# A change to a kernel

A Trainium2 kernel in Tile for eight cores. Each change is traced through the code before it is run; then its result is given, and at the end why.

## The inputs

From the reference program:

~~~python
kernel_name = 'mk_flamingo_gated_d1_seqx_r8_9eaa69'
~~~

The reference program's inputs, by name, type and shape, before any split over the cores:

~~~text
x: bfloat16 [64, 64, 256]
ctx_2048: bfloat16 [64, 64, 256]
g_xattn: bfloat16 [1]
g_ffn: bfloat16 [1]
L0_ffn_gate_w: bfloat16 [32, 256]
L0_ffn_bias_corr: bfloat16 [32]
L0_ffn_up_w: bfloat16 [32, 128, 256]
L0_ffn_down_w: bfloat16 [32, 256, 128]
L0_ffn_shared_up_w: bfloat16 [512, 256]
L0_ffn_shared_down_w: bfloat16 [256, 512]
~~~

## The kernel

This version passes the check below.

~~~python
import numpy as np
import ml_dtypes
import concourse.bass as bass
import concourse.tile as tile
from concourse import mybir
AF = mybir.ActivationFunctionType
ALU = mybir.AluOpType
AX = mybir.AxisListType
F32, BF16, F16, F32R = mybir.dt.float32, mybir.dt.bfloat16, mybir.dt.float16, mybir.dt.float32r
CORES = ("core_a", "core_b", "hbm")
GROUPS = [list(range(8))]
BIG = 1.0e30
LOW = -3.0e38
EPS = 1e-5
NA, NB = 24, 8
def input_shard_spec():
    return {
        "L0_ffn_up_w": (CORES, None, None),
        "L0_ffn_down_w": (CORES, None, None),
        "L0_ffn_shared_up_w": (CORES, None),
        "L0_ffn_shared_down_w": (CORES, None),
    }
def _tables():
    bf = ml_dtypes.bfloat16
    p = np.arange(128)
    ident = np.eye(128, dtype=np.float32)
    tri = ((p[:, None] // 64 == p[None, :] // 64) & (p[:, None] < p[None, :])).astype(np.float32)
    bsel = np.zeros((128, 4, 8), np.float32)
    for j in range(4):
        for h in range(2):
            bsel[h * 64:(h + 1) * 64, j, 2 * j + h] = 1.0
    early = np.zeros((8, 64, 4, 128), np.float32)
    for r in range(8):
        for rp in range(8):
            for ip in range(8):
                for j in range(4):
                    for h in range(2):
                        if 8 * ip + rp < 8 * (2 * j + h) + r:
                            early[r, rp * 8 + ip, j, h * 64:(h + 1) * 64] = 1.0
    cb = np.concatenate([ident, tri, bsel.reshape(128, 32)], axis=1).astype(bf)
    isb = p < 32
    lst = np.zeros((128, 128 + 136 + 5), np.float32)
    lst[:, 0:128] = (isb[:, None] == isb[None, :]) & (p[:, None] < p[None, :])
    lst[:, 128:264] = -1
    lst[~isb, 128:224] = np.arange(96)
    lst[isb, 228:260] = np.arange(32)
    lst[:, 264] = (p % 32) * 512
    lst[:, 265] = (p // 32) * 128
    lst[:, 266] = np.maximum(p // 32 - 1, 0) * 512
    lst[:, 267] = ~isb
    lst[:, 268] = isb
    return cb, ident, early.reshape(8, 64, 512).astype(bf), lst.astype(bf)
def kernel(tc: tile.TileContext, ins: dict, outs: list) -> None:
    nc = tc.nc
    out = outs[0]
    x, ctx = ins["x"], ins["ctx_2048"]
    cb_np, id_np, early_np, lst_np = _tables()
    cb_d = nc.inline_tensor(cb_np, name="t_cb")
    id_d = nc.inline_tensor(id_np, name="t_id")
    early_d = nc.inline_tensor(early_np, name="t_early")
    lst_d = nc.inline_tensor(lst_np, name="t_lst")
    pid = nc.partition_id()
    with tc.sbuf_pool(name="const", bufs=1) as cp, tc.sbuf_pool(name="work", bufs=1) as wp, \
            tc.sbuf_pool(name="rot", bufs=2) as rp:
        xt = wp.tile([128, 4, 256], BF16, name="xt")
        kt = wp.tile([128, 4, 256], BF16, name="kt")
        xv = x.rearrange("(j h r) s d -> r h s j d", r=8, h=2)
        kv = ctx.rearrange("(j h r) s d -> r h s j d", r=8, h=2)
        for h in range(2):
            nc.sync.dma_start(out=xt[h * 64:(h + 1) * 64], in_=xv[bass.ds(pid, 1), h].rearrange("o s j d -> (o s) j d"))
        warm = cp.tile([128, 1], F32, name="warm")
        nc.gpsimd.memset(warm[:], 0.0)
        with tc.manual_schedule(engines={mybir.EngineType.Activation}):
            nc.scalar.activation(warm[:], warm[:], AF.Sigmoid)
            for h in range(2):
                nc.scalar.dma_start(out=kt[h * 64:(h + 1) * 64], in_=kv[bass.ds(pid, 1), h].rearrange("o s j d -> (o s) j d"))
        cb = cp.tile([128, 288], BF16, name="cb")
        nc.sync.dma_start(out=cb[:], in_=cb_d[:, :])
        g2 = cp.tile([128, 2], BF16, name="g2")
        nc.scalar.dma_start(out=g2[:, 0:1], in_=ins["g_xattn"][:].unsqueeze(0).to_broadcast([128, 1]))
        nc.scalar.dma_start(out=g2[:, 1:2], in_=ins["g_ffn"][:].unsqueeze(0).to_broadcast([128, 1]))
        bias = cp.tile([128, 32], BF16, name="bias")
        nc.gpsimd.dma_start(out=bias[:], in_=ins["L0_ffn_bias_corr"][:].unsqueeze(0).to_broadcast([128, 32]))
        dnn = wp.tile([128, 4, 2, 128], BF16, name="dnn")
        nc.sync.dma_start(out=dnn[:].rearrange("p e c h -> p (e c) h"), in_=ins["L0_ffn_down_w"].rearrange("e (c p) h -> p (e c) h", p=128))
        upn = wp.tile([128, 4, 256], BF16, name="upn")
        nc.sync.dma_start(out=upn[:], in_=ins["L0_ffn_up_w"].rearrange("e h d -> h e d"))
        sun = wp.tile([64, 256], BF16, name="sun")
        nc.sync.dma_start(out=sun[:], in_=ins["L0_ffn_shared_up_w"][:, :])
        sdn = wp.tile([32, 512], BF16, name="sdn")
        nc.sync.dma_start(out=sdn[:], in_=ins["L0_ffn_shared_down_w"][:, :])
        gtn = cp.tile([32, 256], BF16, name="gtn")
        nc.sync.dma_start(out=gtn[:], in_=ins["L0_ffn_gate_w"][:, :])
        idf = cp.tile([128, 128], F32, name="idf")
        nc.sync.dma_start(out=idf[:], in_=id_d[:, :])
        early = cp.tile([64, 4, 128], BF16, name="early")
        nc.sync.dma_start(out=early[:], in_=early_d[bass.ds(pid, 1)].rearrange("o p (j t) -> (o p) j t", j=4))
        lst = cp.tile([128, 269], BF16, name="lst")
        nc.sync.dma_start(out=lst[:], in_=lst_d[:, :])
        ident, tri = cb[:, 0:128], cb[:, 128:256]
        mhalf = cp.tile([128, 4], F32, name="mhalf")
        nc.gpsimd.memset(mhalf[:], -0.5)
        onec = cp.tile([128, 1], F16, name="onec")
        nc.gpsimd.memset(onec[:], 1.0)
        zero = cp.tile([1, 256], BF16, name="zero")
        nc.gpsimd.memset(zero[:], 0.0)
        gs = wp.tile([128, 4, 12], F32, name="gs")
        nc.gpsimd.memset(gs[:], LOW)
        msk = wp.tile([128, 4, 36], F32, name="msk")
        nc.gpsimd.memset(msk[:], LOW)
        v8 = wp.tile([128, 4, 2, 8], F32, name="v8")
        nc.gpsimd.memset(v8[:], LOW)
        v8b = wp.tile([128, 4, 2, 8], F32, name="v8b")
        nc.gpsimd.memset(v8b[:], LOW)
        vT = wp.tile([128, 4, 2, 2, 128], F32R, name="vT")
        nc.vector.memset(vT[:].bitcast(F32), 0.0)
        idh = cp.tile([128, 128], F16, name="idh")
        tg = cp.tile([128, 2], F32, name="tg")
        tgh = cp.tile([128, 1], F32, name="tgh")
        pay = wp.tile([128, 2048], BF16, name="pay")
        pays = wp.tile([128, 256], BF16, name="pays")
        wall = wp.tile([128, 8, 2048], BF16, name="wall")
        wsu = wp.tile([128, 2, 8, 64], BF16, name="wsu")
        wsd = wp.tile([128, 8, 128], BF16, name="wsd")
        gT = cp.tile([128, 2, 32], F32, name="gT")
        k32 = wp.tile([128, 4, 256], F32R, name="k32")
        x2 = wp.tile([128, 4, 256], F32, name="x2")
        xnT = wp.tile([128, 2, 512], F16, name="xnT")
        xnTf = wp.tile([128, 2, 512], F32, name="xnTf")
        sc = wp.tile([128, 4, 32], F32, name="sc")
        scc = wp.tile([128, 4, 32], F32, name="scc")
        mk = wp.tile([128, 4, 32], BF16, name="mk")
        pr = wp.tile([128, 32, 6], F32, name="pr")
        rep = wp.tile([128, 4, 12], F32, name="rep")
        rep2 = wp.tile([128, 4, 36], F32, name="rep2")
        gm = wp.tile([128, 4, 8], F32, name="gm")
        qh = wp.tile([128, 4, 256], F32R, name="qh")
        xp = wp.tile([128, 4, 256], F32, name="xp")
        def moments(src, j0, j1, tag):
            n = j1 - j0
            st = rp.tile([128, n, 6], F32, tag="st" + tag, name="st")
            mv = rp.tile([128, n, 2], F32, tag="mv" + tag, name="mv")
            for j in range(n):
                nc.vector.bn_stats(out=st[:, j], in_=src[:, j0 + j])
                nc.vector.bn_aggr(out=mv[:, j], in_=st[:, j])
            ve = rp.tile([128, n], F32, tag="ve" + tag, name="ve")
            nc.vector.tensor_scalar(out=ve[:], in0=mv[:, :, 1], scalar1=EPS, scalar2=None, op0=ALU.add)
            rs = rp.tile([128, n], F32, tag="rs" + tag, name="rs")
            nc.gpsimd.tensor_tensor(out=rs[:], in0=ve[:], in1=mhalf[:, 0:n], op=ALU.pow)
            return n, tag, mv, rs
        def shift(m):
            n, tag, mv, rs = m
            nb = rp.tile([128, n], F32, tag="nb" + tag, name="nb")
            nc.vector.scalar_tensor_tensor(out=nb[:], in0=mv[:, :, 0], scalar=-1.0, in1=rs[:], op0=ALU.mult, op1=ALU.mult)
            return rs, nb
        def route(j0, j1, part=None):
            n = j1 - j0
            js = slice(j0, j1)
            if part != 1:
                route_groups(j0, j1, n, js)
            if part != 0:
                route_experts(j0, j1, n, js)
        def route_groups(j0, j1, n, js):
            nc.vector.tensor_tensor(out=scc[:, js], in0=sc[:, js], in1=bias[:].unsqueeze(1).to_broadcast([128, n, 32]), op=ALU.add)
            sg = scc[:, js].rearrange("p j (g f) -> p (j g) f", f=4)
            pj = pr[:, j0 * 8:j1 * 8]
            nc.vector.tensor_tensor(out=pj[:, :, 0:3], in0=sg[:, :, 0:3], in1=sg[:, :, 1:4], op=ALU.add)
            nc.vector.tensor_tensor(out=pj[:, :, 3:5], in0=sg[:, :, 0:2], in1=sg[:, :, 2:4], op=ALU.add)
            nc.vector.tensor_tensor(out=pj[:, :, 5:6], in0=sg[:, :, 0:1], in1=sg[:, :, 3:4], op=ALU.add)
            nc.vector.tensor_reduce(out=gs[:, js, 0:8], in_=pj.rearrange("p (j g) c -> p j g c", j=n), axis=AX.X, op=ALU.max)
            for j in range(j0, j1):
                nc.vector.max(out=v8[:, j, 0], in_=gs[:, j, 0:8])
        def route_experts(j0, j1, n, js):
            for j in range(j0, j1):
                nc.vector.match_replace(out=rep[:, j], in_to_replace=v8[:, j, :, 0:4], in_values=gs[:, j], imm_value=BIG)
            nc.vector.tensor_scalar(out=gm[:, js], in0=rep[:, js, 0:8], scalar1=BIG, scalar2=None, op0=ALU.is_equal)
            nc.vector.tensor_tensor(out=msk[:, js, 0:32].rearrange("p j (g f) -> p j g f", f=4), in0=scc[:, js].rearrange("p j (g f) -> p j g f", f=4),
                                    in1=gm[:, js].unsqueeze(3).to_broadcast([128, n, 8, 4]), op=ALU.mult)
            for j in range(j0, j1):
                nc.vector.max(out=v8b[:, j, 0], in_=msk[:, j, 0:32])
            for j in range(j0, j1):
                nc.vector.match_replace(out=rep2[:, j], in_to_replace=v8b[:, j, :, 0:4], in_values=msk[:, j], imm_value=BIG)
            nc.vector.tensor_scalar(out=mk[:, js], in0=rep2[:, js, 0:32], scalar1=BIG, scalar2=None, op0=ALU.is_equal)
        with tc.psum_pool(name="pst", bufs=2) as pst, tc.psum_pool(name="pss", bufs=2) as pss, \
                tc.psum_pool(name="pso", bufs=2) as pso:
            vsum = wp.tile([128, 4], F32, name="vsum")
            vs = wp.tile([128, 4], F32, name="vs")
            m2s = []
            def inputs():
                m0 = moments(xt, 0, 1, "a")
                m1 = moments(xt, 1, 2, "b")
                for j in range(4):
                    nc.scalar.activation(k32[:, j], kt[:, j], AF.Copy, accum_out=vsum[:, j:j + 1])
                pv = pst.tile([128, 4, 2, 128], BF16, tag="pt", name="pv")
                for j in range(4):
                    for nt in range(2):
                        nc.tensor.transpose(pv[:, j, nt], kt[:, j, nt * 128:(nt + 1) * 128], ident)
                rs0, nb0 = shift(m0)
                nc.vector.tensor_scalar(out=qh[:, 0], in0=xt[:, 0], scalar1=rs0[:], scalar2=nb0[:], op0=ALU.mult, op1=ALU.add)
                rs1, nb1 = shift(m1)
                nc.vector.tensor_scalar(out=qh[:, 1], in0=xt[:, 1], scalar1=rs1[:], scalar2=nb1[:], op0=ALU.mult, op1=ALU.add)
                m2 = moments(xt, 2, 4, "d")
                for h in range(2):
                    hp_ = slice(h * 64, (h + 1) * 64)
                    nc.scalar.copy(out=vT[:, :, :, h, hp_], in_=pv[:, :, :, hp_])
                nc.scalar.activation(tg[:], g2[:], AF.Tanh)
                m2s.append(shift(m2))
                nc.vector.tensor_scalar(out=tgh[:], in0=tg[:, 0:1], scalar1=0.5, scalar2=None, op0=ALU.mult)
                nc.vector.tensor_scalar(out=vs[:], in0=vsum[:], scalar1=tgh[:], scalar2=None, op0=ALU.mult)
            def queries():
                rs2, nb2 = m2s[0]
                for j in range(2, 4):
                    nc.gpsimd.tensor_scalar(out=qh[:, j], in0=xt[:, j], scalar1=rs2[:, j - 2:j - 1], scalar2=nb2[:, j - 2:j - 1], op0=ALU.mult, op1=ALU.add)
            def residual(js):
                for j in js:
                    nc.gpsimd.tensor_scalar(out=xp[:, j], in0=xt[:, j], scalar1=1.0, scalar2=vs[:, j:j + 1], op0=ALU.mult, op1=ALU.add)
            def small_weights():
                pw = pst.tile([128, 1024], BF16, tag="pt", name="pw")
                for kk in range(2):
                    nc.tensor.transpose(pw[:, kk * 64:(kk + 1) * 64], sun[:, kk * 128:(kk + 1) * 128], ident[0:64, 0:64])
                for c in range(4):
                    nc.tensor.transpose(pw[:, 128 + c * 32:160 + c * 32], sdn[:, c * 128:(c + 1) * 128], ident[0:32, 0:32])
                for kk in range(2):
                    nc.tensor.transpose(pw[:, 256 + kk * 32:288 + kk * 32], gtn[:, kk * 128:(kk + 1) * 128], ident[0:32, 0:32])
                nc.scalar.copy(out=pays[:], in_=pw[:, 0:256])
                nc.vector.tensor_copy(out=gT[:].rearrange("p a b -> p (a b)"), in_=pw[:, 256:320])
            def expert_weights(half):
                pw = pst.tile([128, 2, 4, 128], BF16, tag="pt", name="pw")
                for q in range(2):
                    e = half * 2 + q
                    for kk in range(2):
                        nc.tensor.transpose(pw[:, q, kk], upn[:, e, kk * 128:(kk + 1) * 128], ident)
                    for dd in range(2):
                        nc.tensor.transpose(pw[:, q, 2 + dd], dnn[:, e, dd], ident)
                nc.vector.tensor_copy(out=pay[:, half * 1024:(half + 1) * 1024], in_=pw[:].rearrange("p a b c -> p (a b c)"))
            def spread():
                parts = ((wsu[:], pays[:, 0:128].rearrange("p (k c) -> p k c", k=2), "R p k c -> S p k R c"),
                         (wsd[:], pays[:, 128:256], "R p f -> S p R f"), (wall[:], pay[:], "R p f -> S p R f"))
                with tc.collective(replica_groups=GROUPS, shared_outs=[d for d, _, _ in parts], sems=3, stream="w") as cc:
                    incs = [cc.remote_dma_broadcast_einops(d, v, remote_sem=sem, repeat=pat) for (d, v, pat), sem in zip(parts, cc.sems)]
                    for (d, _, _), sem, inc in zip(parts, cc.sems, incs):
                        cc.wait_inc(sem, inc, acquire=[d])
            ths, lns = {}, {}
            def score(j):
                th = ths[j] = rp.tile([128, 2, 512], F32R, tag="th", bufs=3, name="th")
                for h in range(2):
                    ps = pss.tile([128, 2, 256], F32, tag="ps", name="ps")
                    hp_ = slice(h * 64, (h + 1) * 64)
                    for nt in range(2):
                        nc.tensor.matmul(ps[:, nt], lhsT=qh[hp_, j, nt * 128:(nt + 1) * 128], rhs=k32[hp_, j], start=True, stop=True)
                    nc.scalar.activation(th[:, h], ps[:].rearrange("p a b -> p (a b)"), AF.Tanh, scale=0.0625)
            def mix(j):
                po = pso.tile([128, 256], F32, tag="po", name="po")
                for h in range(2):
                    for nt in range(2):
                        nc.tensor.matmul(po[:], lhsT=vT[:, j, nt, h], rhs=ths[j][:, h, nt * 256:(nt + 1) * 256], start=(h + nt == 0), stop=(h + nt == 2))
                nc.vector.scalar_tensor_tensor(out=x2[:, j], in0=po[:], scalar=tgh[:], in1=xp[:, j], op0=ALU.mult, op1=ALU.add)
                lns[j] = moments(x2, j, j + 1, "c")
            xns = {}
            def norm(j):
                rs, nb = shift(lns[j])
                xns[j] = rp.tile([128, 256], F32, tag="xn", name="xn")
                nc.scalar.activation(xns[j][:], x2[:, j], AF.Identity, bias=nb[:], scale=rs[:])
            def flip(j):
                px = pxs[j] = pst.tile([128, 3, 128], F32, tag="px", name="px")
                for kk in range(2):
                    nc.tensor.transpose(px[:, kk], xns[j][:, kk * 128:(kk + 1) * 128], idf[:])
            def flipped(j):
                nc.scalar.copy(out=xnTf[:, :, j * 128:(j + 1) * 128], in_=pxs[j][:, 0:2])
            def logits(j):
                for kk in range(2):
                    nc.tensor.matmul(pxs[j][:, 2, 0:32], lhsT=xnTf[:, kk, j * 128:(j + 1) * 128], rhs=gT[:, kk], start=(kk == 0), stop=(kk == 1))
            def gate(j):
                nc.scalar.activation(sc[:, j], pxs[j][:, 2, 0:32], AF.Sigmoid)
            def cast(j):
                nc.gpsimd.tensor_copy(out=xnT[:, :, j * 128:(j + 1) * 128], in_=xnTf[:, :, j * 128:(j + 1) * 128])
            pxs = {}
            E = mybir.EngineType
            with tc.manual_schedule(engines={E.PE, E.Activation, E.DVE, E.Pool}):
                inputs()
                score(0)
                residual((0,))
                queries()
                score(1)
                expert_weights(0)
                mix(0)
                expert_weights(1)
                small_weights()
                spread()
                score(2)
                norm(0)
                residual((1, 2, 3))
                mix(1)
                score(3)
                flip(0)
                mix(2)
                flipped(0)
                norm(1)
                mix(3)
                logits(0)
                flip(1)
                gate(0)
                flipped(1)
                norm(2)
                logits(1)
                flip(2)
                gate(1)
                flipped(2)
                route(0, 1, 0)
                norm(3)
                route(0, 1, 1)
                logits(2)
                flip(3)
                gate(2)
                flipped(3)
                logits(3)
                gate(3)
                for j in range(4):
                    cast(j)
                route(1, 3)
                route(3, 4)
        with tc.psum_pool(name="pacc", bufs=1) as pa, tc.psum_pool(name="ph", bufs=2) as ph, \
                tc.sbuf_pool(name="ob", bufs=1) as ob:
            acc0 = pa.tile([128, 512], F32, name="acc0")
            accA = pa.tile([128, 3, 512], F32, name="accA")
            acc = [acc0[:, 0:256]] + [accA[:, j, 0:256] for j in range(3)]
            pool_order = tc.manual_schedule(engines={E.Pool, E.PE})
            pool_order.__enter__()
            nc.gpsimd.tensor_copy(out=idh[:], in_=idf[:])
            pc = ph.tile([8, 32], F32, tag="w", name="pc")
            for j in range(4):
                nc.tensor.matmul(pc[:], lhsT=cb[:, 256 + j * 8:264 + j * 8], rhs=mk[:, j], start=(j == 0), stop=(j == 3))
            cnt = wp.tile([8, 32], BF16, name="cnt")
            nc.vector.tensor_copy(out=cnt[:], in_=pc[:])
            call = wp.tile([64, 32], BF16, name="call")
            with tc.collective(replica_groups=GROUPS, shared_outs=[call[:]], sems=1, stream="c") as cc:
                (recv,) = cc.sems
                inc = cc.remote_dma_broadcast_einops(call[:], cnt[:], remote_sem=recv, repeat="R p c -> S (R p) c")
                cc.wait_inc(recv, inc, acquire=[call[:]])
            pool_order.__exit__(None, None, None)
            wsuf = wsu[:].rearrange("p k r c -> p k (r c)")
            for c in range(4):
                hps = ph.tile([128, 512], F32, tag="h", name="hps")
                for kk in range(2):
                    nc.tensor.matmul(hps[:], lhsT=wsuf[:, kk, c * 128:(c + 1) * 128], rhs=xnT[:, kk], start=(kk == 0), stop=(kk == 1))
                r = rp.tile([128, 512], BF16, tag="r", name="r")
                nc.scalar.activation(r[:], hps[:], AF.Relu)
                g = rp.tile([128, 512], BF16, tag="g", name="g")
                nc.scalar.activation(g[:], r[:], AF.Square)
                for j in range(4):
                    nc.tensor.matmul(acc[j], lhsT=g[:, j * 128:(j + 1) * 128], rhs=wsd[:, :, c * 32:(c + 1) * 32], start=(c == 0), stop=False)
            sm = wp.tile([128, 4, 32], F32, name="sm")
            nc.vector.tensor_tensor(out=sm[:], in0=mk[:], in1=sc[:], op=ALU.mult)
            ssum = wp.tile([128, 4], F32, name="ssum")
            nc.vector.tensor_reduce(out=ssum[:], in_=sm[:], axis=AX.X, op=ALU.add)
            nc.vector.tensor_scalar(out=ssum[:], in0=ssum[:], scalar1=1e-20, scalar2=None, op0=ALU.add)
            rinv = wp.tile([128, 4], F32, name="rinv")
            nc.vector.reciprocal(out=rinv[:], in_=ssum[:])
            nc.vector.tensor_scalar(out=rinv[:], in0=rinv[:], scalar1=2.5, scalar2=None, op0=ALU.mult)
            wgt = wp.tile([128, 4, 32], F32, name="wgt")
            nc.vector.tensor_tensor(out=wgt[:], in0=sm[:], in1=rinv[:].unsqueeze(2).to_broadcast([128, 4, 32]), op=ALU.mult)
            pp = ph.tile([128, 128], F32, tag="w", name="pp")
            nc.tensor.matmul(pp[:], lhsT=tri, rhs=mk[:].rearrange("p j e -> p (j e)"), start=True, stop=False)
            for j in range(4):
                nc.tensor.matmul(pp[:, j * 32:(j + 1) * 32], lhsT=early[:, j], rhs=call[:], start=False, stop=(j == 3))
            wv = wp.tile([128, 128], F16, name="wv")
            nc.vector.scalar_tensor_tensor(out=wv[:], in0=pp[:], scalar=128.0, in1=wgt[:].rearrange("p j e -> p (j e)"), op0=ALU.is_lt, op1=ALU.mult)
            pwt = ph.tile([128, 128], F16, tag="w", name="pwt")
            nc.tensor.transpose(pwt[:], wv[:], idh[:])
            wT = wp.tile([128, 128], F16, name="wT")
            pu = ph.tile([128, 4], F32, tag="w", name="pu")
            nc.tensor.matmul(pu[:, 0:1], lhsT=wv[:], rhs=onec[:], start=True, stop=True)
            act = wp.tile([128, 1], BF16, name="act")
            nc.vector.tensor_scalar(out=act[:], in0=pu[:, 0:1], scalar1=0.0, scalar2=None, op0=ALU.is_gt)
            nc.scalar.copy(out=wT[:], in_=pwt[:])
            nc.tensor.matmul(pu[:, 1:2], lhsT=lst[:, 0:128], rhs=act[:], start=True, stop=True)
            nc.tensor.matmul(pu[:, 2:3], lhsT=ident, rhs=act[:], start=True, stop=True)
            slot = wp.tile([128, 136], BF16, name="slot")
            nc.vector.tensor_scalar(out=slot[:], in0=lst[:, 128:264], scalar1=pu[:, 1:2], scalar2=pu[:, 2:3], op0=ALU.is_equal, op1=ALU.mult)
            pli = ph.tile([1, 512], F32, tag="w", name="pli")
            la = pli[:, 0:300].rearrange("o (r c) -> o r c", c=12)
            nc.tensor.matmul(pli[:, 336:338], lhsT=act[:], rhs=lst[:, 267:269], start=True, stop=True)
            for k in range(3):
                nc.tensor.matmul(la[:, :, 4 * k:4 * k + 4], lhsT=lst[:, 264 + k:265 + k], rhs=slot[:, 0:100], start=True, stop=True)
            nc.tensor.matmul(pli[:, 300:336], lhsT=lst[:, 264:265], rhs=slot[:, 100:136], start=True, stop=True)
            li = wp.tile([1, 340], mybir.dt.int32, name="li")
            nc.vector.tensor_copy(out=li[:, 0:338], in_=pli[:, 0:338])
            hp = [ph.tile([128, 512], F32, tag="h", name=f"hp{k}") for k in range(2)]
            wps = [ph.tile([128, 512], F32, tag="w", name=f"wps{k}") for k in range(2)]
            tt = [wp.tile([128, 256], BF16, name=f"tt{k}") for k in range(2)]
            rr = [wp.tile([128, 256], BF16, name=f"rr{k}") for k in range(2)]
            gg = [wp.tile([128, 256], BF16, name=f"gg{k}") for k in range(2)]
            tmp = ob.tile([128, 3, 256], F32, name="tmp")
            wallf = wall[:].rearrange("p r f -> p (r f)")
            S = {n: tc.alloc_semaphore(n) for n in ("hA", "rA", "gA", "hB", "rB", "gB", "dA", "dB", "dM", "t")}
            done = {(S["dB"], 1): [acc0, tg, zero, li, slot, wT, xnT, wall, *hp, *wps, *rr, *tt, *gg], (S["dM"], 1): [accA, tmp]}
            T, V, A = nc.tensor, nc.vector, nc.scalar
            def trips(eng, tag):
                regs = [eng.alloc_register(f"n{tag}{k}") for k in range(2)]
                eng.load(regs, li[0:1, 336:338])
                for r_, least in zip(regs, (2, 3)):
                    eng.reg_alu(r_, r_, 3, ALU.add)
                    eng.reg_alu(r_, r_, 2, ALU.logical_shift_right)
                    eng.reg_alu(r_, r_, least, ALU.max)
                return [eng.snap(r_, donate=True, min_val=lo_, max_val=hi_) for r_, lo_, hi_ in zip(regs, (2, 3), (NA, NB))]
            accf = accA[:].rearrange("p j c -> p (j c)")
            class Row:
                def __init__(self, regs, tiles):
                    mx = (31 * 512, 384, 1024)
                    v = [T.snap(r_, donate=True, min_val=0, max_val=mx[k // 4]) for k, r_ in enumerate(regs)]
                    self.e, self.j, self.a = v[0:4], v[4:8] if tiles else None, v[8:12] if tiles else None
            def load(off, rows, tiles, tag):
                w = 12 if tiles else 4
                regs = [T.alloc_register(f"{tag}{k}") for k in range(rows * w)]
                T.load(regs, li[0:1, off])
                return [Row(regs[k * w:(k + 1) * w], tiles) for k in range(rows)]
            def up(row, k, col, sem):
                for q in range(2):
                    u = 2 * k + q
                    for kk in range(2):
                        rhs = xnT[:, kk, 0:128] if row.j is None else xnT[:, kk, bass.ds(row.j[u], 128)]
                        T.matmul(hp[k][:, q * 128:(q + 1) * 128], lhsT=wallf[:, kk * 128:][:, bass.ds(row.e[u], 128)], rhs=rhs, start=(kk == 0), stop=(kk == 1))
                    sl = slot[:, col + u:col + u + 1] if isinstance(col, int) else slot[:, u:][:, bass.ds(col, 1)]
                    last = T.matmul(wps[k][:, q * 128:(q + 1) * 128], lhsT=sl.to_broadcast([128, 128]), rhs=wT[:], start=True, stop=True)
                last.then_inc(sem, 1)
            def down(row, k):
                for q in range(2):
                    u = 2 * k + q
                    o = acc0[:, 0:256] if row.a is None else accf[:, bass.ds(row.a[u], 256)]
                    last = T.matmul(o, lhsT=gg[k][:, q * 128:(q + 1) * 128], rhs=wallf[:, 256:][:, bass.ds(row.e[u], 256)], start=False, stop=False)
                return last
            def step(i, prev, row, col, tag):
                for k in range(2):
                    T.wait_ge(S["g" + tag], i * 2 + (k - 1))
                    down(prev, k)
                    up(row, k, col, S["h" + tag])
            def more(i, n, prev, static, tag, base, w, col):
                with T.If(n > i):
                    if static:
                        (row,) = load(slice(base + i * w, base + (i + 1) * w), 1, tag == "A", f"r{tag}{i}_")
                        step(i, prev, row, col + 4 * i, tag)
                        more(i + 1, n, row, static - 1, tag, base, w, col)
                    else:
                        with T.Fori(i, n) as v:
                            p_, r_ = load(bass.ds(v * w + (base - w), 2 * w), 2, tag == "A", f"r{tag}x_")
                            step(v, p_, r_, v * 4 + col, tag)
            with tc.tile_critical(name="moe", done=done):
                na, nb = trips(T, "t")
                a0, a1 = load(slice(0, 24), 2, True, "ra")
                for k in range(2):
                    up(a0, k, 0, S["hA"])
                b0, b1, b2 = load(slice(300, 312), 3, False, "rb")
                step(1, a0, a1, 4, "A")
                more(2, na, a1, 2, "A", 0, 12, 0)
                (al,) = load(bass.ds(na * 12 - 12, 12), 1, True, "rc")
                for k in range(2):
                    T.wait_ge(S["gA"], na * 2 + (k - 1))
                    down(al, k)
                    if k == 1:
                        for a_ in acc[1:]:
                            d = T.matmul(a_, lhsT=zero[:, 0:128], rhs=zero[:, 0:256], start=False, stop=True)
                        d.then_inc(S["dA"], 1)
                    up(b0, k, 100, S["hB"])
                step(1, b0, b1, 104, "B")
                step(2, b1, b2, 108, "B")
                more(3, nb, b2, 2, "B", 300, 4, 100)
                (bl,) = load(bass.ds(nb * 4 + 296, 4), 1, False, "rd")
                for k in range(2):
                    T.wait_ge(S["gB"], nb * 2 + (k - 1))
                    down(bl, k)
                T.matmul(acc0[:, 0:256], lhsT=zero[:, 0:128], rhs=zero[:, 0:256], start=False, stop=True).then_inc(S["dB"], 1)
                na, nb = trips(V, "v")
                def scaled(k, n, r_, g_, c):
                    V.wait_ge(r_, n)
                    V.tensor_tensor(out=tt[k][:], in0=rr[k][:], in1=wps[k][:, 0:256], op=ALU.mult).then_inc(S["t"], 1)
                    V.wait_ge(S["t"], c)
                    V.tensor_tensor(out=gg[k][:], in0=tt[k][:], in1=rr[k][:], op=ALU.mult).then_inc(g_, 1)
                with V.Fori(0, na) as i:
                    for k in range(2):
                        scaled(k, i * 2 + (k + 1), S["rA"], S["gA"], i * 2 + (k + 1))
                with V.Fori(0, nb) as i:
                    for k in range(2):
                        scaled(k, i * 2 + (k + 1), S["rB"], S["gB"], i * 2 + na * 2 + (k + 1))
                na, nb = trips(A, "a")
                def relu(k, n, h_, r_):
                    A.wait_ge(h_, n)
                    A.activation(rr[k][:], hp[k][:, 0:256], AF.Relu).then_inc(r_, 1)
                with A.Fori(0, na) as i:
                    for k in range(2):
                        relu(k, i * 2 + (k + 1), S["hA"], S["rA"])
                for k in range(2):
                    relu(k, k + 1, S["hB"], S["rB"])
                A.wait_ge(S["dA"], 1)
                A.activation(tmp[:], accA[:, :, 0:256], AF.Copy, scale=tg[:, 1:2]).then_inc(S["dM"], 1)
                with A.Fori(1, nb) as i:
                    for k in range(2):
                        relu(k, i * 2 + (k + 1), S["hB"], S["rB"])
            mine = ob.tile([128, 4, 256], BF16, name="mine")
            nc.gpsimd.tensor_tensor(out=mine[:, 1:4], in0=tmp[:], in1=x2[:, 1:4], op=ALU.add)
            nc.vector.scalar_tensor_tensor(out=mine[:, 0], in0=acc0[:, 0:256], scalar=tg[:, 1:2], in1=x2[:, 0], op0=ALU.mult, op1=ALU.add)
            ov = out.rearrange("(j h r) s d -> j h s r d", r=8, h=2)
            for lo, hi in ((1, 4), (0, 1)):
                ev = ob.tile([128, 8, (hi - lo) * 256], BF16, name=f"ev{lo}")
                with tc.collective(replica_groups=GROUPS, shared_outs=[ev[:]], sems=1, stream="o") as cc:
                    (recv,) = cc.sems
                    inc = cc.remote_dma_broadcast_einops(ev[:], mine[:, lo:hi].rearrange("p j d -> p (j d)"), remote_sem=recv, repeat="R p f -> S p R f")
                    cc.wait_inc(recv, inc, acquire=[ev[:]])
                for j in range(lo, hi):
                    for h in range(2):
                        eng = nc.sync if h == 0 else nc.scalar
                        eng.dma_start(out=ov[j, h], in_=ev[h * 64:(h + 1) * 64, :, (j - lo) * 256:(j - lo + 1) * 256])
~~~

## The check

Each version is built for the chip and then run in the instruction-level simulator with its race detector on. The run must end, and the outputs must be finite and agree with the reference within bounds. A version can fail by a data race, a semaphore race, a deadlock, NaN or inf, wrong values, a read of memory that it has not written, or a refusal by the build. The simulator fills memory that was never written with NaN and refuses most reads of bytes that still belong to an earlier tile. Tile gives a tile its slot at its first write; tiles of one tag take their slots in the order in which the code first writes them, while other ready work may be reordered; a deadlock over slots is found when the kernel is built. The race detector takes semaphore waits and drains, with what follows from them, as order. Queue order serves between TensorE's matmuls and transposes, except in the row-tile case below; on another engine it does not order a compute instruction's write after an earlier compute instruction's read, whatever the distance. It also counts as data races, when nothing orders them, two engines on one PSUM bank and 32-partition quadrant, reads included; two matmuls from different row tiles of one tiling mode into one bank and quadrant; and two Pool instructions in which different Q7 cores both read or both write the same 16 partitions, the cores being counted from each operand's start partition. A wait on an engine's compute instruction covers its earlier compute instructions. Most reads of SBUF or PSUM bytes last written under another tensor's name are refused, padding included.

## Change 1, to the kernel above

~~~diff
--- before.py
+++ after.py
@@ -1,3 +1,4 @@
+import contextlib
 import numpy as np
 import ml_dtypes
 import concourse.bass as bass
@@ -12,7 +13,7 @@
 BIG = 1.0e30
 LOW = -3.0e38
 EPS = 1e-5
-NA, NB = 24, 8
+NA, NB = 12, 8
 def input_shard_spec():
     return {
         "L0_ffn_up_w": (CORES, None, None),
@@ -387,9 +388,9 @@
             nc.vector.tensor_copy(out=li[:, 0:338], in_=pli[:, 0:338])
             hp = [ph.tile([128, 512], F32, tag="h", name=f"hp{k}") for k in range(2)]
             wps = [ph.tile([128, 512], F32, tag="w", name=f"wps{k}") for k in range(2)]
-            tt = [wp.tile([128, 256], BF16, name=f"tt{k}") for k in range(2)]
-            rr = [wp.tile([128, 256], BF16, name=f"rr{k}") for k in range(2)]
-            gg = [wp.tile([128, 256], BF16, name=f"gg{k}") for k in range(2)]
+            tt = [wp.tile([128, 2, 256], BF16, name=f"tt{k}") for k in range(2)]
+            rr = [wp.tile([128, 2, 256], BF16, name=f"rr{k}") for k in range(2)]
+            gg = [wp.tile([128, 2, 256], BF16, name=f"gg{k}") for k in range(2)]
             tmp = ob.tile([128, 3, 256], F32, name="tmp")
             wallf = wall[:].rearrange("p r f -> p (r f)")
             S = {n: tc.alloc_semaphore(n) for n in ("hA", "rA", "gA", "hB", "rB", "gB", "dA", "dB", "dM", "t")}
@@ -398,11 +399,11 @@
             def trips(eng, tag):
                 regs = [eng.alloc_register(f"n{tag}{k}") for k in range(2)]
                 eng.load(regs, li[0:1, 336:338])
-                for r_, least in zip(regs, (2, 3)):
-                    eng.reg_alu(r_, r_, 3, ALU.add)
-                    eng.reg_alu(r_, r_, 2, ALU.logical_shift_right)
+                for r_, sh, least in zip(regs, (3, 2), (1, 2)):
+                    eng.reg_alu(r_, r_, 2 ** sh - 1, ALU.add)
+                    eng.reg_alu(r_, r_, sh, ALU.logical_shift_right)
                     eng.reg_alu(r_, r_, least, ALU.max)
-                return [eng.snap(r_, donate=True, min_val=lo_, max_val=hi_) for r_, lo_, hi_ in zip(regs, (2, 3), (NA, NB))]
+                return [eng.snap(r_, donate=True, min_val=lo_, max_val=hi_) for r_, lo_, hi_ in zip(regs, (1, 2), (NA, NB))]
             accf = accA[:].rearrange("p j c -> p (j c)")
             class Row:
                 def __init__(self, regs, tiles):
@@ -414,87 +415,112 @@
                 regs = [T.alloc_register(f"{tag}{k}") for k in range(rows * w)]
                 T.load(regs, li[0:1, off])
                 return [Row(regs[k * w:(k + 1) * w], tiles) for k in range(rows)]
-            def up(row, k, col, sem):
+            def up(row, i, k, col, sem):
+                b = (i % 2) * 256
                 for q in range(2):
                     u = 2 * k + q
+                    cs = slice(b + q * 128, b + (q + 1) * 128)
                     for kk in range(2):
                         rhs = xnT[:, kk, 0:128] if row.j is None else xnT[:, kk, bass.ds(row.j[u], 128)]
-                        T.matmul(hp[k][:, q * 128:(q + 1) * 128], lhsT=wallf[:, kk * 128:][:, bass.ds(row.e[u], 128)], rhs=rhs, start=(kk == 0), stop=(kk == 1))
+                        T.matmul(hp[k][:, cs], lhsT=wallf[:, kk * 128:][:, bass.ds(row.e[u], 128)], rhs=rhs, start=(kk == 0), stop=(kk == 1))
                     sl = slot[:, col + u:col + u + 1] if isinstance(col, int) else slot[:, u:][:, bass.ds(col, 1)]
-                    last = T.matmul(wps[k][:, q * 128:(q + 1) * 128], lhsT=sl.to_broadcast([128, 128]), rhs=wT[:], start=True, stop=True)
+                    last = T.matmul(wps[k][:, cs], lhsT=sl.to_broadcast([128, 128]), rhs=wT[:], start=True, stop=True)
                 last.then_inc(sem, 1)
-            def down(row, k):
+            def down(row, i, k):
                 for q in range(2):
                     u = 2 * k + q
                     o = acc0[:, 0:256] if row.a is None else accf[:, bass.ds(row.a[u], 256)]
-                    last = T.matmul(o, lhsT=gg[k][:, q * 128:(q + 1) * 128], rhs=wallf[:, 256:][:, bass.ds(row.e[u], 256)], start=False, stop=False)
+                    last = T.matmul(o, lhsT=gg[k][:, i % 2, q * 128:(q + 1) * 128], rhs=wallf[:, 256:][:, bass.ds(row.e[u], 256)], start=False, stop=False)
                 return last
-            def step(i, prev, row, col, tag):
-                for k in range(2):
-                    T.wait_ge(S["g" + tag], i * 2 + (k - 1))
-                    down(prev, k)
-                    up(row, k, col, S["h" + tag])
-            def more(i, n, prev, static, tag, base, w, col):
-                with T.If(n > i):
-                    if static:
-                        (row,) = load(slice(base + i * w, base + (i + 1) * w), 1, tag == "A", f"r{tag}{i}_")
-                        step(i, prev, row, col + 4 * i, tag)
-                        more(i + 1, n, row, static - 1, tag, base, w, col)
+            with tc.tile_critical(name="moe", done=done):
+                rows = load(slice(0, 24), 2, True, "ra")
+                for i in range(2):
+                    for k in range(2):
+                        up(rows[i], i, k, 4 * i, S["hA"])
+                pa_, nb = trips(T, "t")
+                with T.If(pa_ > 1):
+                    nxt = load(slice(24, 48), 2, True, "rn")
+                    for i in range(2):
+                        for k in range(2):
+                            T.wait_ge(S["gA"], 2 * i + k + 1)
+                            down(rows[i], i, k)
+                            up(nxt[i], i, k, 8 + 4 * i, S["hA"])
+                    with T.If(pa_ > 2):
+                        with T.Fori(2, pa_) as v:
+                            for i in range(2):
+                                (old,) = load(bass.ds(v * 24 + (12 * i - 24), 12), 1, True, f"rx{i}_")
+                                (new,) = load(bass.ds(v * 24 + 12 * i, 12), 1, True, f"ry{i}_")
+                                for k in range(2):
+                                    T.wait_ge(S["gA"], v * 4 + (2 * i + k - 3))
+                                    down(old, i, k)
+                                    up(new, i, k, v * 8 + 4 * i, S["hA"])
+                rb = load(slice(300, 316), 4, False, "rb")
+                lastA = load(bass.ds(pa_ * 24 - 24, 24), 2, True, "rl")
+                for i in range(2):
+                    for k in range(2):
+                        T.wait_ge(S["gA"], pa_ * 4 + (2 * i + k - 3))
+                        d = down(lastA[i], i, k)
+                        if i == 1 and k == 1:
+                            for a_ in acc[1:]:
+                                d = T.matmul(a_, lhsT=zero[:, 0:128], rhs=zero[:, 0:256], start=False, stop=True)
+                            d.then_inc(S["dA"], 1)
+                        up(rb[i], i, k, 100 + 4 * i, S["hB"])
+                def rest(i):
+                    if i < NB:
+                        with T.If(nb <= i):
+                            finish(i)
+                        with T.Else():
+                            if i == 4:
+                                rb.extend(load(slice(316, 332), 4, False, "re"))
+                            for k in range(2):
+                                T.wait_ge(S["gB"], 2 * i - 3 + k)
+                                down(rb[i - 2], i, k)
+                                up(rb[i], i, k, 100 + 4 * i, S["hB"])
+                            rest(i + 1)
                     else:
-                        with T.Fori(i, n) as v:
-                            p_, r_ = load(bass.ds(v * w + (base - w), 2 * w), 2, tag == "A", f"r{tag}x_")
-                            step(v, p_, r_, v * 4 + col, tag)
-            with tc.tile_critical(name="moe", done=done):
-                na, nb = trips(T, "t")
-                a0, a1 = load(slice(0, 24), 2, True, "ra")
-                for k in range(2):
-                    up(a0, k, 0, S["hA"])
-                b0, b1, b2 = load(slice(300, 312), 3, False, "rb")
-                step(1, a0, a1, 4, "A")
-                more(2, na, a1, 2, "A", 0, 12, 0)
-                (al,) = load(bass.ds(na * 12 - 12, 12), 1, True, "rc")
-                for k in range(2):
-                    T.wait_ge(S["gA"], na * 2 + (k - 1))
-                    down(al, k)
-                    if k == 1:
-                        for a_ in acc[1:]:
-                            d = T.matmul(a_, lhsT=zero[:, 0:128], rhs=zero[:, 0:256], start=False, stop=True)
-                        d.then_inc(S["dA"], 1)
-                    up(b0, k, 100, S["hB"])
-                step(1, b0, b1, 104, "B")
-                step(2, b1, b2, 108, "B")
-                more(3, nb, b2, 2, "B", 300, 4, 100)
-                (bl,) = load(bass.ds(nb * 4 + 296, 4), 1, False, "rd")
-                for k in range(2):
-                    T.wait_ge(S["gB"], nb * 2 + (k - 1))
-                    down(bl, k)
-                T.matmul(acc0[:, 0:256], lhsT=zero[:, 0:128], rhs=zero[:, 0:256], start=False, stop=True).then_inc(S["dB"], 1)
-                na, nb = trips(V, "v")
-                def scaled(k, n, r_, g_, c):
+                        finish(i)
+                def finish(n):
+                    for i in (n - 2, n - 1):
+                        for k in range(2):
+                            T.wait_ge(S["gB"], 2 * i + k + 1)
+                            down(rb[i], i, k)
+                    T.matmul(acc0[:, 0:256], lhsT=zero[:, 0:128], rhs=zero[:, 0:256], start=False, stop=True).then_inc(S["dB"], 1)
+                rest(2)
+                pa_, nb = trips(V, "v")
+                def scaled(i, k, n, r_, g_, c):
                     V.wait_ge(r_, n)
-                    V.tensor_tensor(out=tt[k][:], in0=rr[k][:], in1=wps[k][:, 0:256], op=ALU.mult).then_inc(S["t"], 1)
+                    V.tensor_tensor(out=tt[k][:, i], in0=rr[k][:, i], in1=wps[k][:, i * 256:(i + 1) * 256], op=ALU.mult).then_inc(S["t"], 1)
                     V.wait_ge(S["t"], c)
-                    V.tensor_tensor(out=gg[k][:], in0=tt[k][:], in1=rr[k][:], op=ALU.mult).then_inc(g_, 1)
-                with V.Fori(0, na) as i:
-                    for k in range(2):
-                        scaled(k, i * 2 + (k + 1), S["rA"], S["gA"], i * 2 + (k + 1))
-                with V.Fori(0, nb) as i:
-                    for k in range(2):
-                        scaled(k, i * 2 + (k + 1), S["rB"], S["gB"], i * 2 + na * 2 + (k + 1))
-                na, nb = trips(A, "a")
-                def relu(k, n, h_, r_):
+                    V.tensor_tensor(out=gg[k][:, i], in0=tt[k][:, i], in1=rr[k][:, i], op=ALU.mult).then_inc(g_, 1)
+                with V.Fori(0, pa_) as v:
+                    for m in range(4):
+                        scaled(m // 2, m % 2, v * 4 + (m + 1), S["rA"], S["gA"], v * 4 + (m + 1))
+                with V.Fori(0, nb, 2) as v:
+                    for i in range(2):
+                        with contextlib.ExitStack() as es:
+                            if i:
+                                es.enter_context(V.If(v + 1 < nb))
+                            for k in range(2):
+                                scaled(i, k, v * 2 + (2 * i + k + 1), S["rB"], S["gB"], pa_ * 4 + v * 2 + (2 * i + k + 1))
+                pa_, nb = trips(A, "a")
+                def relu(i, k, n, h_, r_):
                     A.wait_ge(h_, n)
-                    A.activation(rr[k][:], hp[k][:, 0:256], AF.Relu).then_inc(r_, 1)
-                with A.Fori(0, na) as i:
-                    for k in range(2):
-                        relu(k, i * 2 + (k + 1), S["hA"], S["rA"])
-                for k in range(2):
-                    relu(k, k + 1, S["hB"], S["rB"])
+                    A.activation(rr[k][:, i], hp[k][:, i * 256:(i + 1) * 256], AF.Relu).then_inc(r_, 1)
+                with A.Fori(0, pa_) as v:
+                    for m in range(4):
+                        relu(m // 2, m % 2, v * 4 + (m + 1), S["hA"], S["rA"])
+                for m in range(4):
+                    relu(m // 2, m % 2, m + 1, S["hB"], S["rB"])
                 A.wait_ge(S["dA"], 1)
                 A.activation(tmp[:], accA[:, :, 0:256], AF.Copy, scale=tg[:, 1:2]).then_inc(S["dM"], 1)
-                with A.Fori(1, nb) as i:
-                    for k in range(2):
-                        relu(k, i * 2 + (k + 1), S["hB"], S["rB"])
+                with A.If(nb > 2):
+                    with A.Fori(2, nb, 2) as v:
+                        for i in range(2):
+                            with contextlib.ExitStack() as es:
+                                if i:
+                                    es.enter_context(A.If(v + 1 < nb))
+                                for k in range(2):
+                                    relu(i, k, v * 2 + (2 * i + k + 1), S["hB"], S["rB"])
             mine = ob.tile([128, 4, 256], BF16, name="mine")
             nc.gpsimd.tensor_tensor(out=mine[:, 1:4], in0=tmp[:], in1=x2[:, 1:4], op=ALU.add)
             nc.vector.scalar_tensor_tensor(out=mine[:, 0], in0=acc0[:, 0:256], scalar=tg[:, 1:2], in1=x2[:, 0], op0=ALU.mult, op1=ALU.add)
~~~

### Trace

1. Hunks in order.
 - `import contextlib`; `NA, NB = 24, 8` becomes `12, 8`, the snap bound for A trips.
 - `tt`, `rr`, `gg` become `[128, 2, 256]` BF16: 512 B more per partition for each of six tiles, 3 KiB in all. `hp` and `wps` keep `[128, 512]` F32, tags "h" and "w".
 - `trips`: shifts 3 and 2, minima 1 and 2.
 - `up` takes `i` and writes columns `b = (i % 2) * 256` of `hp[k]` and `wps[k]`; `down` reads `gg[k][:, i % 2]`.
 - TensorE stream: two rows issued up front, then pairs of rows per trip, then an unrolled `rest(2)` for B with `T.If`/`T.Else`.
 - VectorE and ScalarE streams: four units per A trip, indexed `[:, i]`; B in steps of two with a guarded second half. Semaphores hA, rA, gA, hB, rB, gB, t, dA, dB, dM remain.

2. Trip counts. `li[336]` counts active A slots, at most 96. With shift 3: (96 + 7) >> 3 = 12, which matches `NA = 12`. For B, at most 32: (32 + 3) >> 2 = 8, which matches `NB`. An empty A gives max(0, 1) = 1, and B gives at least 2, so the two rows issued unconditionally in each phase are covered. Slot columns with no expert hold zero, so padded units contribute zero weight. This agrees on all engines.

3. Row offsets in `li`. A rows are 12 wide, two per trip, 24 words. The first load is 0:24, `nxt` is 24:48, a middle trip v = 5 reads 96:108 and 108:120 as old and 120:132, 132:144 as new; the last, v = 11, reads new 264:276 and 276:288, below 300. `lastA` with pa = 12 reads 264:288, with pa = 1 reads 0:24. B reads 300:316 and 316:332, below 336. `li[:, 0:338]` is written by the VectorE copy. Every word read has a writer.

4. Slot columns: prologue uses 0 and 4 plus u, `nxt` 8 and 12, the loop `v * 8 + 4 * i`; v = 11, i = 1, u = 3 gives 95. B uses 100 + 4i + u, up to 131. All lie inside 136.

5. Semaphore values for gA. VectorE raises gA to v·4 + m + 1 for unit m = 2i + k. `nxt` waits for 2i + k + 1, that is 1 to 4, which are trip 0's units. In the loop, v = 2, i = 0, k = 0 waits for 8 − 3 = 5, trip 1's first unit; v = 11, i = 1, k = 1 waits for 44 + 0 = 44, trip 10's last. `lastA` with pa = 1 waits for 1 to 4, with pa = 12 for 45 to 48. For B, `rest` at i = 2 waits for 1 and 2, which are rb[0]; `finish(nb)` waits for 2i + k + 1. S["t"] continues at pa·4. No count is short, so no hang is visible here.

6. SBUF reuse of the doubled buffers. Can ScalarE overwrite `rr[k][:, 0]` while VectorE still reads it? The next relu on that half waits for hA from an `up` that follows TensorE's wait on gA of the same unit, and gA is raised by the last VectorE reader. `gg[k][:, 0]` is rewritten after rA, which follows relu, which follows an `up` issued after the `down`; TensorE completes matmuls in order, so that read is finished. These close.

7. PSUM. `hp[k]` has 512 F32 per partition, 2048 B, exactly one bank; `wps[k]` likewise. Formerly each unit used columns 0:256 and the next `up` into that bank came only after gA for the preceding one. Now rows 0 and 1 use the two halves of the same bank. Does anything order the use of one half against the other half?
 The prologue is:
 `for i in range(2): for k in range(2): up(rows[i], i, k, 4 * i, S["hA"])`
 with no `wait_ge` inside. TensorE issues: up(0, k=0) writes hp[0][:, 0:256], wps[0][:, 0:256], hA = 1; up(0, k=1) writes hp[1] and wps[1], hA = 2; up(1, k=0) writes hp[0][:, 256:512], wps[0][:, 256:512], hA = 3.
 ScalarE at v = 0, m = 0: `A.wait_ge(h_, n)` with n = 1, then `A.activation(rr[k][:, i], hp[k][:, i * 256:(i + 1) * 256], ...)` reads hp[0][:, 0:256]. Its only precondition is hA ≥ 1. up(1, k=0) has no wait on rA or gA. The ScalarE read of bank hp[0] and the TensorE write of the same bank are therefore unordered, on all four quadrants.

8. Do the disjoint columns protect it? The Trainium skill's page on PSUM states that a collision is by bank and 32-partition quadrant, also at disjoint columns, and that the hardware neither arbitrates nor stalls; it asks for semaphore guards by bank. The check counts the same. The matmul outputs span 128 partitions and the activation reads 128, so no quadrant separates them.

9. Does `tile_critical` let Tile add an order? Inside it the printed code places its own semaphores, and none links relu(0, 0) to up(1, 0). The `load` of both rows precedes the loop, and `trips(T, "t")` comes after it, so neither stands between.

10. The same holds elsewhere. In `nxt`, i = 0, k = 0 TensorE waits for gA ≥ 1 and writes hp[0][:, 0:256], while ScalarE may read hp[0][:, 256:512] for unit 3 (hA ≥ 3). VectorE reading wps[0][:, 0:256] for unit 1 (rA ≥ 1) is also unordered against up(1, k=0) into wps[0][:, 256:512]. B repeats it in `rest`.

11. Remaining places. `accA` is read by ScalarE only after dA, and later B matmuls write acc0, another bank, so that closes. The bits: `start=True` clears the whole bank's bits, but each half's group is finished before the other half starts, so no sum is lost. `T.Else()` after `T.If` and the register count rest on builder lines not shown. The 3 KiB growth in SBUF is small.

12. Weighing. Values, counts and indices agree, and no cycle of waits appears. The fault met first is in the prologue: TensorE writing the second half of the bank `hp[0]` with nothing ordering it against ScalarE's read of the first half, followed by the same on `wps` with VectorE. It is missing on every schedule, because no semaphore joins them. A build refusal over unseen control flow is a smaller possibility. The forecast is a data race by PSUM bank conflict.

Verdict before the run: it fails with a data race (chance of passing: 5 in 100).

### Result

The version failed with a data race.

~~~text
concourse.bass_interp.WorkerRaceCondition: Worker process crashed during simulation: 1 (exit code 1), 2 (exit code 1), 3 (exit code 1), 4 (exit code 1), 5 (exit code 1), 6 (exit code 1), 7 (exit code 1), 8 (exit code 1)
Worker 1 raised bass_rust.PsumBankConflict: PSUM bank conflict (core 0): PE WRITE(hp0_588) and the earlier Activation READ(hp0_588) both use PSUM bank 6, partitions 0-31, and nothing orders them: the earlier instruction is Activation instruction #43 and engine PE is only synchronized with Activation instructions through #42. Two engines may not access one 2048-byte PSUM bank within the same 32-partition quadrant at the same time, reads included and whether or not their bytes overlap (here partitions 0-127 on Activation and 0-127 on PE): the bank is one single-ported RAM per partition and the h [cut]
Prior Instruction I-1114 : ACT Activation wait:S[hA]>=R[Activation_tmp_1111] out=[dt.bfloat16@rr0_594_set:[[512, 128], [1, 256]]] in=[dt.float32@hp0_588_set:[[512, 128], [1, 256]], 0, 1, 0] func=ActivationFunctionType.Relu  update:S[rA]++1 layer=timed_kernel
Current Instruction I-614 :  PE Matmult out=[dt.float32@hp0_588_set+256:[[512, 128], [1, 128]]] in=[dt.float16@xnT_172_set:R[PE_tmp_1587][[1024, 128], [1, 128]], dt.bfloat16@wall_166_set:R[PE_tmp_1591][[16384, 128], [1, 128]]] start_tensor_calc=True stop_tensor_calc=False tile_size=(128, 128) tile_position=(0, 0)  layer=timed_kernel
Prior Instruction Traceback:
File "kernel.py", line 511, in kernel
relu(m // 2, m % 2, v * 4 + (m + 1), S["hA"], S["rA"])
File "kernel.py", line 508, in relu
~~~

## Trying a fix

Step 7: I-1114 is relu(0, 0) reading hp0_588 at 0:256; I-614 writes it at +256, so it belongs to an `up` with i = 1; bank 6, unordered. Giving each unit one bank, `hp` and `wps` data together, lets the existing h, r, g semaphores serialize it; step 10's places close too.

~~~diff
--- before.py
+++ after.py
@@ -417,13 +417,14 @@
                 return [Row(regs[k * w:(k + 1) * w], tiles) for k in range(rows)]
             def up(row, i, k, col, sem):
-                b = (i % 2) * 256
+                bank = (hp, wps)[i % 2][k]
                 for q in range(2):
                     u = 2 * k + q
-                    cs = slice(b + q * 128, b + (q + 1) * 128)
+                    cs = slice(q * 128, (q + 1) * 128)
+                    cw = slice(256 + q * 128, 256 + (q + 1) * 128)
                     for kk in range(2):
                         rhs = xnT[:, kk, 0:128] if row.j is None else xnT[:, kk, bass.ds(row.j[u], 128)]
-                        T.matmul(hp[k][:, cs], lhsT=wallf[:, kk * 128:][:, bass.ds(row.e[u], 128)], rhs=rhs, start=(kk == 0), stop=(kk == 1))
+                        T.matmul(bank[:, cs], lhsT=wallf[:, kk * 128:][:, bass.ds(row.e[u], 128)], rhs=rhs, start=(kk == 0), stop=(kk == 1))
                     sl = slot[:, col + u:col + u + 1] if isinstance(col, int) else slot[:, u:][:, bass.ds(col, 1)]
-                    last = T.matmul(wps[k][:, cs], lhsT=sl.to_broadcast([128, 128]), rhs=wT[:], start=True, stop=True)
+                    last = T.matmul(bank[:, cw], lhsT=sl.to_broadcast([128, 128]), rhs=wT[:], start=True, stop=True)
                 last.then_inc(sem, 1)
             def down(row, i, k):
@@ -490,5 +491,5 @@
                 def scaled(i, k, n, r_, g_, c):
                     V.wait_ge(r_, n)
-                    V.tensor_tensor(out=tt[k][:, i], in0=rr[k][:, i], in1=wps[k][:, i * 256:(i + 1) * 256], op=ALU.mult).then_inc(S["t"], 1)
+                    V.tensor_tensor(out=tt[k][:, i], in0=rr[k][:, i], in1=(hp, wps)[i][k][:, 256:512], op=ALU.mult).then_inc(S["t"], 1)
                     V.wait_ge(S["t"], c)
                     V.tensor_tensor(out=gg[k][:, i], in0=tt[k][:, i], in1=rr[k][:, i], op=ALU.mult).then_inc(g_, 1)
@@ -506,5 +507,5 @@
                 def relu(i, k, n, h_, r_):
                     A.wait_ge(h_, n)
-                    A.activation(rr[k][:, i], hp[k][:, i * 256:(i + 1) * 256], AF.Relu).then_inc(r_, 1)
+                    A.activation(rr[k][:, i], (hp, wps)[i][k][:, 0:256], AF.Relu).then_inc(r_, 1)
                 with A.Fori(0, pa_) as v:
                     for m in range(4):
~~~

Four units get four separate banks. In each, TensorE finishes both halves before hA or hB, ScalarE reads before rA or rB, VectorE reads before gA or gB, and the next `up` waits for that same unit. Each accumulation pair closes before another start, so cleared bits lose nothing. Counts and space stay the same. The remaining risk is a later fault in the new control flow, never reached by the failing run; passing is likely. Chance of passing: 87 in 100.

The patched version passed the check.

The run confirms the cure: with separate banks for the four units, neither the reported conflict nor another fault stops the check; the patched version was not run on a chip. No wait was added, and the two rows per trip, doubled buffers and B unrolling remain. No printed overlap is given up, since relu and the multiply of one unit were already ordered by rA or rB. The six replaced lines and the added line for `cw` were tested only together.

## Why change 1 failed

The rule that decides the case, on the Trainium skill's PSUM page and in the check, goes by bank and 32-partition quadrant, reads included, whatever the columns.

In the earlier kernel relu also read `hp[k][:, 0:256]`, but every next `up` into that bank stood behind `T.wait_ge(S["g" + tag], i * 2 + (k - 1))` or, at the turn from A to B, `T.wait_ge(S["gA"], na * 2 + (k - 1))`.

A chip is at risk too: the PSUM page measures PSUM_COLLISION when such accesses overlap in time, disjoint columns included, and mostly wrong data for the colliding reader. Not run.

The trace in hindsight. Steps 7 and 8 decided it: the missing wait in the prologue, and the rule by bank and quadrant. The result settles step 9's doubt: Tile added no order inside the critical section. Step 11 left `T.Else()` and the registers to lines not shown; the build reached simulation, and the patched version passed with them. The second fault of steps 10 and 12, VectorE reading `wps[0]` against `up(1, k=0)`, follows from the code but no run shows it. The patched version does not have it: the broadcast weights of a unit lie in columns 256:512 of the unit's own bank, read after rA or rB and rewritten only after that unit's g wait.

To carry over. When a change double-buffers a PSUM tile by splitting it into column halves, check whether both halves lie in one 2 KiB bank and are used on the same 32-partition quadrants; if so, check whether waits order each TensorE write to one half against the ScalarE or VectorE read of the other.
